# A change to a kernel

A Trainium2 kernel in Tile. Each change is traced through the code before it is run; then its result is given, and at the end why.

## The inputs

From the reference program:

~~~python
kernel_name = 'mk_seq_postln_d2_jaxref_r8_99eb1a'
~~~

The reference program's inputs, by name, type and shape:

~~~text
L0_attn_x: float32 [2, 1024, 128]
L0_attn_Wq: float32 [512, 128]
L0_attn_Wk: float32 [512, 128]
L0_attn_Wv: float32 [1024, 128]
L0_attn_Wg: float32 [1024, 128]
L0_attn_Wo: float32 [128, 1024]
L0_attn_gn_weight: float32 [1024]
L0_attn_gn_bias: float32 [1024]
L0_ffn_norm1_w: float32 [128]
L0_ffn_norm2_w: float32 [128]
L0_ffn_Wq: float32 [128, 128]
L0_ffn_Wdkv: float32 [64, 128]
L0_ffn_Wuk: float32 [128, 64]
L0_ffn_Wuv: float32 [128, 64]
L0_ffn_Wo: float32 [128, 128]
L0_ffn_ln_g: float32 [64]
L0_ffn_ln_b: float32 [64]
L0_ffn_gate_w: float32 [4, 128]
L0_ffn_gate_b: float32 [4]
L0_ffn_W1: float32 [4, 512, 128]
L0_ffn_b1: float32 [4, 512]
L0_ffn_W2: float32 [4, 128, 512]
L0_ffn_b2: float32 [4, 128]
L1_attn_Wq: float32 [128, 128]
L1_attn_bq: float32 [128]
L1_attn_Wk: float32 [128, 128]
L1_attn_bk: float32 [128]
L1_attn_Wv: float32 [128, 128]
L1_attn_bv: float32 [128]
L1_attn_Wo: float32 [128, 128]
L1_ffn_weight: float32 [128, 128]
~~~

## The kernel

This version passes the check below.

~~~python
from contextlib import ExitStack
import concourse.bass as bass
import concourse.tile as tile
from concourse import mybir
from concourse.masks import make_causal_mask, make_identity
from concourse._compat import with_exitstack
F32 = mybir.dt.float32
AF = mybir.ActivationFunctionType
ALU = mybir.AluOpType
AX = mybir.AxisListType
PSUM = bass.MemoryType.PSUM
P = 128
B, T = 2, 1024
BT = 512
NB = T // BT
NC = BT // P
RH, RD, RV = 8, 64, 128
NG, GH, HD = 4, 4, 8
HW = 32
ONE, NEG0, NEG1 = 8, 9, 10
NE, FF = 4, 512
NF = FF // P
NEG = -1.0e9
NH = NG * GH
VW = HD + 1
VN = (NH - 1) * VW + HW
AHEAD = 11
def _columns(*parts):
    at, out = 0, {}
    for name, n in parts:
        out[name] = (at, n)
        at += n
    return out, at
R_CONST, R_CONST_N = _columns(
    ("cs", 2 * T), ("decay", RH * P), ("gq", RH // 2 * P), ("gk", RH), ("gc", RH // 2)
)
R_W, R_W_N = _columns(
    ("wq", 512), ("wqs", 512), ("wk", 512), ("wks", 512), ("wg", 1024), ("wv", 1024), ("wo", 1024)
)
COLS, COLS_N = _columns(
    ("gn_w", RH), ("gn_b", RH), ("norm1", 1), ("norm2", 1), ("ln_g", 1), ("ln_b", 1),
    ("b1", NE * NF), ("bq", NG), ("bk", NG),
    ("one", 1), ("q_first", 1), ("q_last", 1), ("k_first", 1), ("k_last", 1),
)
M_W, M_W_N = _columns(
    ("wq", 512), ("wqs", 512), ("wdkv", 64), ("wo", 128), ("gate", NE), ("w1", NE * FF), ("w2", NE * FF)
)
M_K, M_K_N = _columns(("wuk", 512), ("wuks", 512), ("wuv", 128))
L_W, L_W_N = _columns(("wq", 512), ("wk", 512), ("wv", 128), ("wo", 128), ("wt", 128))
ROWS, ROWS_N = _columns(("b2", NE * P), ("gate_b", NE), ("bv", P))
@with_exitstack
def block_kernel(
    ctx: ExitStack,
    tc: tile.TileContext,
    x: bass.AP,
    r_const: bass.AP,
    r_w: bass.AP,
    cols: bass.AP,
    m_const: bass.AP,
    m_w: bass.AP,
    m_k: bass.AP,
    l_w: bass.AP,
    rows: bass.AP,
    out: bass.AP,
):
    nc = tc.nc
    const = ctx.enter_context(tc.tile_pool(name="const", bufs=1))
    keep = ctx.enter_context(tc.tile_pool(name="keep", bufs=1))
    small = ctx.enter_context(tc.tile_pool(name="small", bufs=4))
    pools = {}
    def open_banks(stack):
        pools["ps"] = stack.enter_context(tc.tile_pool(name="ps", bufs=3, space=PSUM))
        pools["po"] = stack.enter_context(tc.tile_pool(name="po", bufs=2, space=PSUM))
    def wide(name):
        return pools["ps"].tile([P, 2, BT], F32, tag="wide", name=name)
    def bank(name):
        return pools["po"].tile([P, BT], F32, tag="bank", name=name)
    def mm(o, lhsT, rhs, start=True, stop=True):
        nc.tensor.matmul(o, lhsT, rhs, start=start, stop=stop)
    ident = const.tile([P, P], F32, name="ident")
    make_identity(nc, ident)
    causal = const.tile([P, BT], F32, name="causal")
    nc.gpsimd.memset(causal, 0.0)
    make_causal_mask(nc, causal[:, BT - P :], mask_val=-1.0e30)
    nhalf = const.tile([P, 16], F32, name="nhalf")
    nc.gpsimd.memset(nhalf, -0.5)
    ones = const.tile([P, P], F32, name="ones")
    nc.gpsimd.memset(ones, 1.0)
    rank = const.tile([P, NE], F32, name="rank")
    for e in range(NE):
        nc.gpsimd.memset(rank[:, e : e + 1], float(NE - e))
    def dims(j):
        return slice(j * HW, j * HW + HD)
    def dense_rows(j):
        return slice(j * HD * NG, (j + 1) * HD * NG)
    cols_sb = const.tile([P, COLS_N], F32, name="cols_sb")
    nc.scalar.dma_start(out=cols_sb, in_=cols)
    def col(name, i=0, rows_=P):
        at, _ = COLS[name]
        return cols_sb[:rows_, at + i : at + i + 1]
    def rstd(var, n, eps, mult=1.0):
        r = small.tile([P, n], F32, tag=f"rstd{n}", name="rstd")
        nc.gpsimd.tensor_scalar(r, var, mult, eps, ALU.mult, ALU.add)
        nc.gpsimd.tensor_tensor(r, r, nhalf[:, :n], ALU.pow)
        return r
    def moments(parts):
        n = len(parts)
        st = small.tile([P, n, 6], F32, tag=f"st{n}", name="st")
        mv = small.tile([P, n, 2], F32, tag=f"mv{n}", name="mv")
        for i, part in enumerate(parts):
            nc.vector.bn_stats(st[:, i, :], part)
            nc.vector.bn_aggr(mv[:, i, :], st[:, i, :])
        return mv
    def normalize(outs, parts, eps):
        mv = moments(parts)
        r = rstd(mv[:, :, 1], len(parts), eps)
        for i, (o, part) in enumerate(zip(outs, parts)):
            nc.vector.tensor_scalar(
                o, part, mv[:, i, 0:1], r[:, i : i + 1], ALU.subtract, ALU.mult
            )
    x1 = [[keep.tile([P, NC, P], F32, name=f"x1_{b}_{k}") for k in range(NB)] for b in range(B)]
    with ExitStack() as rc:
        rps = rc.enter_context(tc.tile_pool(name="rps", bufs=2, space=PSUM))
        rpo = rc.enter_context(tc.tile_pool(name="rpo", bufs=2, space=PSUM))
        racc = rc.enter_context(tc.tile_pool(name="racc", bufs=1, space=PSUM))
        rconst = rc.enter_context(tc.tile_pool(name="rconst", bufs=1))
        two = rc.enter_context(tc.tile_pool(name="r2", bufs=2))
        x_sb = {}
        def load_x(m):
            t = two.tile([P, NC, P], F32, tag="x", name=f"x_{m}", bufs=3)
            nc.sync.dma_start(
                out=t, in_=x[m * BT : (m + 1) * BT, :].rearrange("(c p) d -> p c d", p=P)
            )
            x_sb[m] = t
        load_x(0)
        rw = {}
        for i, (name, (at, n)) in enumerate(R_W.items()):
            rw[name] = rconst.tile([P, n], F32, name=f"r_{name}")
            (nc.sync, nc.scalar)[i % 2].dma_start(out=rw[name], in_=r_w[:, at : at + n])
            if i == 1:
                cs = rconst.tile([P, 2, T], F32, name="r_cs")
                at, n = R_CONST["cs"]
                cs_in = r_const[:, at : at + n].rearrange("p (a t) -> p a t", a=2)
                nc.gpsimd.dma_start(out=cs[:, :, :P], in_=cs_in[:, :, :P])
                at = n
                rest = rconst.tile([P, R_CONST_N - n], F32, name="r_rest")
                nc.gpsimd.dma_start(out=rest, in_=r_const[:, at:])
                nc.gpsimd.dma_start(out=cs[:, :, P:], in_=cs_in[:, :, P:])
        def load(src, pack, n_rows, engine, prefix):
            got = {}
            for name, (at, n) in pack.items():
                got[name] = const.tile([n_rows, n], F32, name=f"{prefix}_{name}")
                engine.dma_start(out=got[name], in_=src[:, at : at + n])
            return got
        mcs = const.tile([P, 2 * T], F32, name="mcs")
        for j in range(GH):
            nc.sync.dma_start(
                out=mcs[dense_rows(j), :],
                in_=m_const[dims(j), :].unsqueeze(1).to_broadcast([HD, NG, 2 * T]),
            )
        mw = load(m_w, {n: M_W[n] for n in M_W if n not in ("w1", "w2")}, P, nc.sync, "m")
        mk = load(m_k, M_K, 64, nc.sync, "mk")
        lw = load(l_w, L_W, P, nc.sync, "l")
        for got, names in ((mw, ("wq", "wqs")), (mk, ("wuk", "wuks")), (lw, ("wq", "wk"))):
            for name in names:
                full = got[name].rearrange("p (g j w) -> p j w g", j=GH, w=HW)
                dense = const.tile([full.shape[0], P], F32, name=f"dense_{name}_{len(got)}")
                nc.gpsimd.tensor_copy(
                    dense.rearrange("p (j d g) -> p j d g", j=GH, d=HD), full[:, :, :HD, :]
                )
                got[name] = dense
        bias = {}
        for name in ("bq", "bk"):
            at, _ = COLS[name]
            bias[name] = const.tile([P, 1], F32, name=f"dense_{name}")
            for j in range(GH):
                nc.scalar.dma_start(out=bias[name][dense_rows(j), :], in_=cols[dims(j), at : at + NG])
        rowb = const.tile([P, ROWS_N], F32, name="rowb")
        nc.gpsimd.dma_start(out=rowb, in_=rows.partition_broadcast(P))
        def row(name):
            at, n = ROWS[name]
            return rowb[:, at : at + n]
        def const_of(name):
            at, n = R_CONST[name]
            at -= R_CONST["cs"][1]
            return rest[:, at : at + n]
        decay = const_of("decay")
        gq = const_of("gq").rearrange("p (g t) -> p g t", g=RH // 2)
        gk = const_of("gk")
        gc = const_of("gc")
        wo = rw["wo"].rearrange("p (h f) -> p h f", h=RH)
        wv = rconst.tile([P, RH, RV], F32, name="r_wvc")
        def center():
            mean = rconst.tile([P, RH], F32, name="r_mean")
            wv_in = rw["wv"].rearrange("p (h v) -> p h v", h=RH)
            nc.vector.tensor_reduce(mean, wv_in, AX.X, ALU.add)
            nc.vector.tensor_scalar(mean, mean, 1.0 / RV, None, ALU.mult)
            nc.vector.tensor_tensor(
                wv, wv_in, mean.unsqueeze(2).to_broadcast([P, RH, RV]), ALU.subtract
            )
        wv_rows = wv.rearrange("p h v -> p (h v)")
        RG = RH // 2
        n_chunks = B * T // P
        per_seq = T // P
        def rwide(name):
            return rps.tile([P, 2, RG, P], F32, tag="rwide", name=name)
        def rbank(name):
            return rpo.tile([P, BT], F32, tag="rbank", name=name)
        xT, qT, kT, qd, sg, v, res, mv, pout, state, on = ({} for _ in range(11))
        def transpose_x(n):
            m, c = divmod(n, NC)
            if c == 0 and m + 1 < B * NB:
                load_x(m + 1)
            tp = rbank("xT_ps")
            nc.tensor.transpose(tp[:, :P], x_sb[m][:, c, :], ident)
            xT[n] = two.tile([P, P], F32, tag="xT", name="xT", bufs=3)
            nc.scalar.copy(xT[n], tp[:, :P])
        def rotary(n, w, ws, dst, tag):
            pr = rwide("pr")
            for i, name in enumerate((w, ws)):
                for g in range(RG):
                    mm(pr[:, i, g, :], rw[name][:, g * P : (g + 1) * P], xT[n])
            at = n % per_seq * P
            tt = two.tile([P, 2, RG, P], F32, tag="rope", name="rope")
            nc.vector.tensor_tensor(
                tt, pr, cs[:, :, at : at + P].unsqueeze(2).to_broadcast([P, 2, RG, P]), ALU.mult
            )
            dst[n] = two.tile([P, RG, P], F32, tag=tag, name=tag)
            nc.gpsimd.tensor_tensor(dst[n], tt[:, 0], tt[:, 1], ALU.add)
        def decayed_q(n):
            qd[n] = two.tile([P, RG, P], F32, tag="qd", name="qd")
            nc.gpsimd.tensor_tensor(qd[n], qT[n], gq, ALU.mult)
        def gate(n):
            pg = rwide("pg")
            for h in range(RH):
                mm(pg[:, h % 2, h // 2, :], rw["wg"][:, h * P : (h + 1) * P], xT[n])
            sg[n] = two.tile([P, 2, RG, P], F32, tag="sg", name="sg")
            nc.scalar.activation(sg[n], pg, AF.Silu)
        def values(n):
            pv = rwide("pv")
            for i in range(2):
                mm(
                    pv[:, i].rearrange("p g v -> p (g v)"), xT[n],
                    wv_rows[:, i * BT : (i + 1) * BT],
                )
            v[n] = two.tile([P, RH, RV], F32, tag="v", name="v")
            nc.scalar.copy(v[n].rearrange("p h v -> p (h v)"), pv.rearrange("p a g v -> p (a g v)"))
        def opens(n):
            return n % per_seq == 0
        def scores(n):
            psc = rwide("psc")
            for g in range(RG):
                for a in range(2):
                    rws = slice(a * RD, (a + 1) * RD)
                    mm(psc[:, a, g, :], kT[n][rws, g, :], qT[n][rws, g, :])
            sm = two.tile([P, 2, RG, P], F32, tag="sm", name="sm")
            nc.vector.tensor_tensor(
                sm.rearrange("p a g t -> p (a g t)"), psc.rearrange("p a g t -> p (a g t)"),
                decay, ALU.mult,
            )
            pout[n] = racc.tile([P, 2, RG, P], F32, tag="pout", name="pout")
            if not opens(n):
                for g in range(RG):
                    for a in range(2):
                        rws = slice(a * RD, (a + 1) * RD)
                        nc.tensor.matmul(
                            pout[n][:, a, g, :], qd[n][rws, g, :], state[n - 1][rws, g, :],
                            start=g == 0, stop=False, skip_group_check=True,
                        )
            return sm
        def keys_by_token(n):
            pk = rbank("pk")
            for g in range(RG):
                nc.tensor.transpose(pk[:, g * P : (g + 1) * P], kT[n][:, g, :], ident)
            kd = two.tile([P, RH, RD], F32, tag="kd", name="kd")
            nc.vector.tensor_tensor(
                kd,
                pk.rearrange("p (h d) -> p h d", h=RH),
                gk.unsqueeze(2).to_broadcast([P, RH, RD]),
                ALU.mult,
            )
            return kd
        def weighted(n, sm):
            for g in range(RG):
                for a in range(2):
                    nc.tensor.matmul(
                        pout[n][:, a, g, :], sm[:, a, g, :], v[n][:, 2 * g + a, :],
                        start=opens(n) and g == 0, stop=True, skip_group_check=True,
                    )
        def carry(n, kd):
            pst = rbank("pst")
            for h in range(RH):
                g, a = divmod(h, 2)
                mm(pst[a * RD : (a + 1) * RD, g * P : (g + 1) * P], kd[:, h, :], v[n][:, h, :])
            new = two.tile([P, RG, RV], F32, tag="state", name="state")
            flat_new = new.rearrange("p g v -> p (g v)")
            if opens(n):
                nc.vector.tensor_copy(flat_new, pst)
            else:
                old = two.tile([P, RG, RV], F32, tag="old", name="old")
                nc.gpsimd.tensor_tensor(
                    old, state[n - 1], gc.unsqueeze(2).to_broadcast([P, RG, RV]), ALU.mult
                )
                nc.vector.tensor_tensor(flat_new, pst, old.rearrange("p g v -> p (g v)"), ALU.add)
            state[n] = new
        def group_norm(n):
            sq = two.tile([P, 2, RG, P], F32, tag="sq", name="sq")
            nc.scalar.activation(sq, pout[n], AF.Square)
            ss = small.tile([P, RH], F32, tag="ss8", name="ss8")
            nc.vector.tensor_reduce(
                ss, sq.rearrange("p a g v -> p (a g) v"), AX.X, ALU.add
            )
            return rstd(ss, RH, 1e-5, 1.0 / RV)
        def normal(n, r):
            on[n] = two.tile([P, 2, RG, P], F32, tag="on", name="on")
            nc.vector.tensor_tensor(
                on[n], pout[n],
                r.rearrange("p (a g) -> p a g", a=2).unsqueeze(3).to_broadcast([P, 2, RG, P]),
                ALU.mult,
            )
        def gated(n):
            pt = rwide("pt")
            for a in range(2):
                for g in range(RG):
                    nc.tensor.transpose(pt[:, a, g, :], on[n][:, a, g, :], ident)
            og = two.tile([P, 2, RG, P], F32, tag="og", name="og")
            return pt, og
        def affine(n, pt, og, heads):
            for i in heads:
                a, g = divmod(i, RG)
                h = 2 * g + a
                nc.scalar.activation(
                    og[:, a, g, :], pt[:, a, g, :], AF.Identity, bias=col("gn_b", h), scale=col("gn_w", h)
                )
        def output(n, og):
            py = rbank("py")
            for i in range(RH):
                a, g = divmod(i, RG)
                mm(py[:, :P], og[:, a, g, :], wo[:, 2 * g + a, :], start=i == 0, stop=i == RH - 1)
            m, c = divmod(n, NC)
            if c == 0:
                res[m] = two.tile([P, NC, P], F32, tag="res", name="res")
                mv[m] = small.tile([P, NC, 2], F32, tag="mv4", name="mv4")
            nc.vector.tensor_tensor(res[m][:, c, :], py[:, :P], x_sb[m][:, c, :], ALU.add)
            st = small.tile([P, 6], F32, tag="st", name="st")
            nc.vector.bn_stats(st, res[m][:, c, :])
            nc.vector.bn_aggr(mv[m][:, c, :], st)
            return (m, rstd(mv[m][:, :, 1], NC, 1e-5)) if c == NC - 1 else None
        def layer_norm(m, r):
            b, k = divmod(m, NB)
            for c in range(NC):
                nc.vector.tensor_scalar(
                    x1[b][k][:, c, :], res[m][:, c, :], mv[m][:, c, 0:1], r[:, c : c + 1],
                    ALU.subtract, ALU.mult,
                )
        with tc.manual_schedule():
            transpose_x(0)
            rotary(0, "wq", "wqs", qT, "qT")
            rotary(0, "wk", "wks", kT, "kT")
            transpose_x(1)
            decayed_q(0)
            gate(0)
            center()
            values(0)
            block = None
            for n in range(n_chunks + 1):
                now, nxt, before = n < n_chunks, n + 1 < n_chunks, n > 0
                keeps = now and not opens(n + 1)
                if now:
                    sm = scores(n)
                    if keeps:
                        kd = keys_by_token(n)
                if before:
                    pt, og = gated(n - 1)
                    affine(n - 1, pt, og, range(4))
                if now:
                    weighted(n, sm)
                    if keeps:
                        carry(n, kd)
                    r = group_norm(n)
                if nxt:
                    rotary(n + 1, "wq", "wqs", qT, "qT")
                if before:
                    affine(n - 1, pt, og, range(4, RH))
                    nc.vector.tensor_tensor(og, og, sg[n - 1], ALU.mult)
                if n + 2 < n_chunks:
                    transpose_x(n + 2)
                if nxt:
                    rotary(n + 1, "wk", "wks", kT, "kT")
                    decayed_q(n + 1)
                    gate(n + 1)
                if now:
                    normal(n, r)
                if block:
                    layer_norm(*block)
                    block = None
                if before:
                    block = output(n - 1, og)
                if nxt:
                    values(n + 1)
            layer_norm(*block)
    late = ctx.enter_context(tc.tile_pool(name="late", bufs=1))
    for i, name in enumerate(("w1", "w2")):
        at, n = M_W[name]
        mw[name] = late.tile([P, n], F32, name=f"m_{name}")
        (nc.sync, nc.scalar)[i].dma_start(out=mw[name], in_=m_w[:, at : at + n])
    v_aug = [late.tile([P, T // P, VN], F32, name=f"v_aug_{b}") for b in range(B)]
    def v_heads(b):
        return v_aug[b][:, :, : NH * VW].rearrange("p t (h w) -> p t h w", w=VW)
    for b in range(B):
        nc.gpsimd.memset(v_aug[b], 0.0)
        nc.gpsimd.memset(v_heads(b)[:, :, :, HD : HD + 1], 1.0)
    zeros = late.tile([P, T], F32, name="zeros")
    nc.gpsimd.memset(zeros, 0.0)
    m_pad = [late.tile([P, NC, GH, HW], F32, name=f"m_pad_{i}") for i in range(2)]
    for t in m_pad:
        nc.gpsimd.memset(t, 0.0)
    o_tok = [[late.tile([P, NC, P], F32, name=f"o_tok_{b}_{k}") for k in range(NB)] for b in range(B)]
    x2 = [[late.tile([P, NC, P], F32, name=f"x2_{b}_{k}") for k in range(NB)] for b in range(B)]
    def transposed(src, name):
        tp = bank(name)
        for c in range(NC):
            nc.tensor.transpose(tp[:, c * P : (c + 1) * P], src[:, c, :], ident)
        return tp
    def rmsnorm_T(work, src, weight):
        sq = work.tile([P, NC, P], F32, tag="tmp", name="sq")
        nc.gpsimd.tensor_tensor(sq, src, src, ALU.mult)
        ss = small.tile([P, NC], F32, tag="ss", name="ss")
        nc.vector.tensor_reduce(ss, sq, AX.X, ALU.add)
        r = rstd(ss, NC, 1e-6, 1.0 / P)
        xn = work.tile([P, NC, P], F32, tag="xn", name="xn")
        nc.gpsimd.tensor_tensor(xn, src, r.unsqueeze(2).to_broadcast([P, NC, P]), ALU.mult)
        tp = transposed(xn, "xn_ps")
        xnT = work.tile([P, BT], F32, tag="xnT", name="xnT")
        nc.vector.tensor_scalar(xnT, tp, weight, None, ALU.mult)
        return xnT
    def attention(qT, kT, masked, scale):
        stack = ExitStack()
        ring = stack.enter_context(tc.tile_pool(name="ring", bufs=1, space=PSUM))
        work = stack.enter_context(tc.tile_pool(name="awork", bufs=2))
        esp = stack.enter_context(tc.tile_pool(name="es", bufs=3))
        turn = [0]
        def slot(name):
            turn[0] += 1
            return ring.tile([P, BT], F32, tag=f"b{turn[0] % 8}", name=name)
        def hrows(j):
            return slice(j * HW, (j + 1) * HW)
        steps = [(b, k, g) for b in range(B) for k in range(NB) for g in range(NG)]
        s_items, t_items = [], []
        for i, (b, k, g) in enumerate(steps):
            if masked:
                s_items += [(i, c, half, BT) for half in range(k) for c in range(NC)]
                s_items += [(i, c, k, (c + 1) * P) for c in reversed(range(NC))]
                t_items += [(i, kt, max(0, kt * P - k * BT)) for kt in range((k + 1) * NC)]
            else:
                s_items += [(i, c, half, BT) for half in range(NB) for c in range(NC)]
                t_items += [(i, kt, 0) for kt in range(T // P)]
        s_last = {it[0]: n for n, it in enumerate(s_items)}
        t_last = {it[0]: n for n, it in enumerate(t_items)}
        parts, es, sums = {}, {}, {}
        def score(item, heads):
            i, c, half, n = item
            b, k, g = steps[i]
            q, kk = qT[b][:, g, :], kT[b][:, g, :]
            tok = slice(k * BT + c * P, k * BT + (c + 1) * P)
            if i not in parts:
                parts[i] = small.tile([P, NC, GH, NB], F32, tag="parts", name="parts")
            got = []
            for j in heads:
                sc = slot("sc")
                rws = hrows(j)
                mm(sc[:, :n], q[rws, tok], kk[rws, half * BT : half * BT + n])
                got.append((j, sc))
            return got
        def maxima(item, got):
            i, c, half, n = item
            k = steps[i][1]
            for j, sc in got:
                part = parts[i][:, c, j, half : half + 1]
                if masked and half == k:
                    spare = work.tile([P, BT], F32, tag="spare", name="spare")
                    nc.vector.tensor_tensor_reduce(
                        out=spare[:, :n], in0=sc[:, :n], in1=causal[:, BT - n :], scale=1.0,
                        scalar=-3.0e38, op0=ALU.add, op1=ALU.max, accum_out=part,
                    )
                else:
                    nc.vector.tensor_reduce(part, sc[:, :n], AX.X, ALU.max)
        def shifts(i):
            k = steps[i][1]
            n_half = k + 1 if masked else NB
            nc.vector.tensor_reduce(
                m_pad[i % 2][:, :, :, ONE], parts[i][:, :, :, :n_half], AX.X, ALU.max, negate=True
            )
        def enter(i):
            b, k, g = steps[i]
            tp = slot("m_ps")
            src = m_pad[i % 2].rearrange("p c j w -> p c (j w)")
            for c in range(NC):
                nc.tensor.transpose(tp[:, c * P : (c + 1) * P], src[:, c, :], ident)
            blk = qT[b][:, g, k * BT : (k + 1) * BT]
            nc.vector.tensor_tensor(blk, tp, blk, ALU.add)
        def shifted(n_item, heads):
            i, kt, lo = t_items[n_item]
            b, k, g = steps[i]
            q, kk = qT[b][:, g, :], kT[b][:, g, :]
            n = BT - lo
            if n_item not in es:
                es[n_item] = esp.tile([P, GH, BT], F32, tag="es", name="es")
            got = []
            for j in heads:
                sct = slot("sct")
                rws = hrows(j)
                mm(sct[:, :n], kk[rws, kt * P : (kt + 1) * P], q[rws, k * BT + lo : (k + 1) * BT])
                got.append((j, sct))
            return got
        def exps(n_item, got):
            i, kt, lo = t_items[n_item]
            n = BT - lo
            for j, sct in got:
                nc.scalar.activation(es[n_item][:, j, :n], sct[:, :n], AF.Exp, scale=scale)
        def bar(n_item):
            i, kt, lo = t_items[n_item]
            if masked and kt * P >= steps[i][1] * BT:
                d = es[n_item][:, :, :P]
                nc.gpsimd.affine_select(
                    out=d, in_=d, pattern=[[0, GH], [1, P]], compare_op=ALU.is_ge, fill=0.0,
                    base=0, channel_multiplier=-1,
                )
        def product(n_item):
            i, kt, lo = t_items[n_item]
            b, k, g = steps[i]
            acc = slot("acc")
            for j in range(GH):
                at = (g * GH + j) * VW
                mm(acc[hrows(j), lo:], v_aug[b][:, kt, at : at + HW], es[n_item][:, j, : BT - lo])
            if kt == 0:
                sums[i] = work.tile([P, BT], F32, tag="oT", name="oT")
                nc.scalar.copy(sums[i], acc)
            else:
                part = work.tile([P, BT], F32, tag="part", name="part")
                nc.scalar.copy(part[:, lo:], acc[:, lo:])
                nc.gpsimd.tensor_tensor(sums[i][:, lo:], sums[i][:, lo:], part[:, lo:], ALU.add)
        def finish(i):
            b, k, g = steps[i]
            tp = slot("o_ps")
            for c in range(NC):
                nc.tensor.transpose(tp[:, c * P : (c + 1) * P], sums[i][:, c * P : (c + 1) * P], ident)
            tp = tp.rearrange("p (h w) -> p h w", w=HW)
            rec = small.tile([P, NC * GH], F32, tag="rec", name="rec")
            nc.vector.reciprocal(rec, tp[:, :, ONE])
            nc.vector.tensor_tensor(
                o_tok[b][k][:, :, g * GH * HD : (g + 1) * GH * HD].rearrange(
                    "p c (j d) -> p c j d", d=HD
                ),
                tp[:, :, :HD].rearrange("p (c j) d -> p c j d", c=NC),
                rec.rearrange("p (c j) -> p c j", c=NC).unsqueeze(3).to_broadcast([P, NC, GH, HD]),
                ALU.mult,
            )
        n_items = len(s_items)
        with tc.manual_schedule():
            for tick in range(n_items + AHEAD + 4):
                si = tick if tick < n_items else None
                ti = tick - AHEAD if 0 <= tick - AHEAD < n_items else None
                for s_heads, t_heads in (((0, 1), (2, 3)), ((2, 3), (0, 1))):
                    got_s = score(s_items[si], s_heads) if si is not None else ()
                    got_t = shifted(ti, t_heads) if ti is not None else ()
                    if si is not None:
                        maxima(s_items[si], got_s)
                    if ti is not None:
                        exps(ti, got_t)
                if ti is not None:
                    bar(ti)
                if si is not None and s_last[s_items[si][0]] == si:
                    shifts(s_items[si][0])
                ai = tick - AHEAD - 1
                if 0 <= ai < n_items:
                    product(ai)
                si = tick - 1
                if 0 <= si < n_items and s_last[s_items[si][0]] == si:
                    enter(s_items[si][0])
                ai = tick - AHEAD - 3
                if 0 <= ai < n_items and t_last[t_items[ai][0]] == ai:
                    finish(t_items[ai][0])
        stack.close()
    def project(work, src, w, name):
        tp = transposed(src, f"{name}T_ps")
        oT = work.tile([P, BT], F32, tag="oT", name=f"{name}T")
        nc.vector.tensor_copy(oT, tp)
        py = bank(f"{name}_ps")
        for c in range(NC):
            mm(py[:, c * P : (c + 1) * P], oT[:, c * P : (c + 1) * P], w)
        return py
    def flat(t):
        return t.rearrange("p c d -> p (c d)")
    def padding(qT, kT, barred):
        for g in range(NG):
            q, k = qT[:, g, :], kT[:, g, :]
            nc.gpsimd.memset(q, 0.0)
            nc.scalar.activation(k, zeros, AF.Identity, bias=col("one"))
            if barred:
                for t, at, name in (
                    (q, 0, "q_first"), (q, T - 1, "q_last"), (k, 0, "k_first"), (k, T - 1, "k_last"),
                ):
                    nc.gpsimd.tensor_tensor(t[:, at : at + 1], t[:, at : at + 1], col(name), ALU.add)
    def spread(dst, blk, dense):
        for j in range(GH):
            nc.sync.dma_start(out=dst[dims(j), :, blk], in_=dense[dense_rows(j), :])
    def mla_inputs(work, b, qT, kT):
        for k in range(NB):
            blk = slice(k * BT, (k + 1) * BT)
            xnT = rmsnorm_T(work, x1[b][k], col("norm1"))
            if k == 0:
                padding(qT, kT, False)
            pl = bank("pl")
            for c in range(NC):
                mm(pl[:, c * 64 : (c + 1) * 64], xnT[:, c * P : (c + 1) * P], mw["wdkv"])
            lat = work.tile([P, NC, 64], F32, tag="lat", name="lat")
            normalize(
                [lat[:, c, :] for c in range(NC)],
                [pl[:, c * 64 : (c + 1) * 64] for c in range(NC)],
                1e-5,
            )
            tp = bank("lat_ps")
            for c in range(NC):
                nc.tensor.transpose(tp[:64, c * P : (c + 1) * P], lat[:, c, :], ident)
            latT = work.tile([64, BT], F32, tag="latT", name="latT")
            nc.vector.tensor_scalar(
                latT, tp[:64, :], col("ln_g", 0, 64), col("ln_b", 0, 64), ALU.mult, ALU.add
            )
            pv = bank("mpv")
            for c in range(NC):
                mm(pv[:, c * P : (c + 1) * P], latT[:, c * P : (c + 1) * P], mk["wuv"])
            nc.scalar.copy(
                v_heads(b)[:, k * NC : (k + 1) * NC, :, :HD],
                pv.rearrange("p (c h d) -> p c h d", c=NC, d=HD),
            )
            for dst, w, ws, src in (
                (qT, mw["wq"], mw["wqs"], xnT), (kT, mk["wuk"], mk["wuks"], latT)
            ):
                pr = wide("mpr")
                mm(pr[:, 0, :], w, src)
                mm(pr[:, 1, :], ws, src)
                tt = work.tile([P, 2, BT], F32, tag="mrope", name="mrope")
                nc.vector.tensor_tensor(
                    tt, pr, mcs.rearrange("p (a t) -> p a t", a=2)[:, :, blk], ALU.mult
                )
                dense = work.tile([P, BT], F32, tag="dense", name="dense", bufs=4)
                nc.vector.tensor_tensor(dense, tt[:, 0, :], tt[:, 1, :], ALU.add)
                spread(dst, blk, dense)
    def experts(work, b, k, xa):
        xnT = rmsnorm_T(work, xa, col("norm2"))
        pg = bank("pgate")
        for c in range(NC):
            mm(pg[:, c * NE : (c + 1) * NE], xnT[:, c * P : (c + 1) * P], mw["gate"])
        lg = small.tile([P, NC, NE], F32, tag="lg", name="lg")
        nc.vector.tensor_tensor(
            lg,
            pg[:, : NC * NE].rearrange("p (c e) -> p c e", e=NE),
            row("gate_b").unsqueeze(1).to_broadcast([P, NC, NE]),
            ALU.add,
        )
        top = small.tile([P, NC], F32, tag="top", name="top")
        oh = small.tile([P, NC, NE], F32, tag="oh", name="oh")
        top_b = top.unsqueeze(2).to_broadcast([P, NC, NE])
        nc.vector.tensor_reduce(top, lg, AX.X, ALU.max)
        nc.vector.tensor_tensor(oh, lg, top_b, ALU.is_equal)
        nc.vector.tensor_tensor(oh, oh, rank.unsqueeze(1).to_broadcast([P, NC, NE]), ALU.mult)
        top2 = small.tile([P, NC], F32, tag="top2", name="top2")
        nc.vector.tensor_reduce(top2, oh, AX.X, ALU.max)
        nc.vector.tensor_tensor(oh, oh, top2.unsqueeze(2).to_broadcast([P, NC, NE]), ALU.is_equal)
        acc = work.tile([P, NC, P], F32, tag="res", name="moe_acc")
        nc.gpsimd.tensor_tensor(acc, x1[b][k], xa, ALU.add)
        for e in range(NE):
            hT = work.tile([P, NF, BT], F32, tag="hT", name="hT")
            for f in range(0, NF, 2):
                ph = wide("ph")
                for i in range(2):
                    at = e * FF + (f + i) * P
                    mm(ph[:, i, :], mw["w1"][:, at : at + P], xnT)
                bias = [col("b1", e * NF + f + i) for i in range(2)]
                nc.scalar.activation(hT[:, f, :], ph[:, 0, :], AF.Relu, bias=bias[0])
                nc.vector.tensor_scalar(hT[:, f + 1, :], ph[:, 1, :], bias[1], 0.0, ALU.add, ALU.max)
            py = bank("pmoe")
            for c in range(NC):
                for f in range(NF):
                    at = (e * NF + f) * P
                    mm(
                        py[:, c * P : (c + 1) * P], hT[:, f, c * P : (c + 1) * P],
                        mw["w2"][:, at : at + P], start=f == 0, stop=f == NF - 1,
                    )
            ye = work.tile([P, NC, P], F32, tag="tmp", name="ye")
            nc.vector.tensor_tensor(
                ye,
                py.rearrange("p (c d) -> p c d", c=NC),
                row("b2")[:, e * P : (e + 1) * P].unsqueeze(1).to_broadcast([P, NC, P]),
                ALU.add,
            )
            nc.gpsimd.tensor_tensor(ye, ye, oh[:, :, e : e + 1].to_broadcast([P, NC, P]), ALU.mult)
            nc.gpsimd.tensor_tensor(acc, acc, ye, ALU.add)
        normalize(
            [x2[b][k][:, c, :] for c in range(NC)], [acc[:, c, :] for c in range(NC)], 1e-5
        )
    def heads_tiles(pool, name):
        return [pool.tile([P, NG, T], F32, name=f"{name}_{b}") for b in range(B)]
    with ExitStack() as mc:
        qk = mc.enter_context(tc.tile_pool(name="mqk", bufs=1))
        qT, kT = heads_tiles(qk, "mqT"), heads_tiles(qk, "mkT")
        with ExitStack() as ic:
            open_banks(ic)
            work = ic.enter_context(tc.tile_pool(name="mwork", bufs=2))
            for b in range(B):
                mla_inputs(work, b, qT[b], kT[b])
        attention(qT, kT, True, HD**-0.5)
    with ExitStack() as ec:
        open_banks(ec)
        work = ec.enter_context(tc.tile_pool(name="ework", bufs=2))
        for b in range(B):
            for k in range(NB):
                py = project(work, o_tok[b][k], mw["wo"], "mo")
                xa = work.tile([P, NC, P], F32, tag="xa", name="xa")
                nc.vector.tensor_tensor(flat(xa), py, flat(x1[b][k]), ALU.add)
                experts(work, b, k, xa)
    w3 = late.tile([P, P], F32, name="w3")
    below = late.tile([P, P], F32, name="below")
    sc3 = late.tile([P, 3], F32, name="sc3")
    def ternary():
        wt = lw["wt"]
        rs = small.tile([P, 1], F32, tag="rs", name="rs")
        nc.vector.tensor_reduce(rs, wt, AX.X, ALU.add, apply_absolute_value=True)
        pw = bank("pw")
        mm(pw[:, :1], ones, rs)
        nc.vector.tensor_scalar(sc3[:, 0:1], pw[:, :1], 1.0 / (P * P), 1e-5, ALU.mult, ALU.max)
        nc.vector.tensor_scalar(sc3[:, 1:2], sc3[:, 0:1], 0.5, None, ALU.mult)
        nc.vector.tensor_scalar(sc3[:, 2:3], sc3[:, 0:1], -0.5, None, ALU.mult)
        nc.vector.tensor_scalar(w3, wt, sc3[:, 1:2], sc3[:, 0:1], ALU.is_gt, ALU.mult)
        nc.vector.tensor_scalar(below, wt, sc3[:, 2:3], sc3[:, 0:1], ALU.is_lt, ALU.mult)
        nc.vector.tensor_tensor(w3, w3, below, ALU.subtract)
    def attn_inputs(work, b, qT, kT):
        for k in range(NB):
            blk = slice(k * BT, (k + 1) * BT)
            tp = transposed(x2[b][k], "x2_ps")
            x2T = work.tile([P, BT], F32, tag="xnT", name="x2T")
            nc.vector.tensor_copy(x2T, tp)
            if k == 0:
                padding(qT, kT, True)
            pv = bank("lpv")
            for c in range(NC):
                mm(pv[:, c * P : (c + 1) * P], x2T[:, c * P : (c + 1) * P], lw["wv"])
            for c in range(NC):
                nc.vector.tensor_tensor(
                    v_heads(b)[:, k * NC + c, :, :HD],
                    pv[:, c * P : (c + 1) * P].rearrange("p (h d) -> p h d", d=HD),
                    row("bv").rearrange("p (h d) -> p h d", d=HD),
                    ALU.add,
                )
            pr = wide("lpr")
            mm(pr[:, 0, :], lw["wq"], x2T)
            mm(pr[:, 1, :], lw["wk"], x2T)
            for i, (dst, name) in enumerate(((qT, "bq"), (kT, "bk"))):
                dense = work.tile([P, BT], F32, tag="dense", name="dense", bufs=4)
                nc.scalar.activation(dense, pr[:, i, :], AF.Identity, bias=bias[name])
                spread(dst, blk, dense)
    with ExitStack() as ac:
        qk = ac.enter_context(tc.tile_pool(name="lqk", bufs=1))
        qT, kT = heads_tiles(qk, "lqT"), heads_tiles(qk, "lkT")
        with ExitStack() as ic:
            open_banks(ic)
            work = ic.enter_context(tc.tile_pool(name="lwork", bufs=2))
            ternary()
            for b in range(B):
                attn_inputs(work, b, qT[b], kT[b])
        attention(qT, kT, False, HD**-0.5)
    with ExitStack() as oc:
        open_banks(oc)
        work = oc.enter_context(tc.tile_pool(name="owork", bufs=2))
        for b in range(B):
            for k in range(NB):
                py = project(work, o_tok[b][k], lw["wo"], "lo")
                r3 = work.tile([P, NC, P], F32, tag="r3", name="r3")
                nc.vector.tensor_tensor(flat(r3), py, flat(x2[b][k]), ALU.add)
                x3 = work.tile([P, NC, P], F32, tag="x3", name="x3")
                normalize([x3[:, c, :] for c in range(NC)], [r3[:, c, :] for c in range(NC)], 1e-5)
                py = project(work, x3, w3, "lf")
                r4 = work.tile([P, NC, P], F32, tag="r4", name="r4")
                nc.vector.tensor_tensor(flat(r4), py, flat(x3), ALU.add)
                ob = work.tile([P, NC, P], F32, tag="ob", name="ob")
                normalize([ob[:, c, :] for c in range(NC)], [r4[:, c, :] for c in range(NC)], 1e-5)
                at = b * T + k * BT
                nc.sync.dma_start(
                    out=out[at : at + BT, :].rearrange("(c p) d -> p c d", p=P), in_=ob
                )
def _rotary(n_pos, half):
    import numpy as np
    f4 = np.float32
    inv = (f4(1.0) / np.power(f4(10000.0), np.arange(half, dtype=f4) / f4(half))).astype(f4)
    ang = np.arange(n_pos, dtype=f4)[:, None] * inv[None, :]
    return np.cos(ang, dtype=f4), np.sin(ang, dtype=f4)
def _constants():
    import numpy as np
    f4 = np.float32
    c, s = _rotary(T, RD // 2)
    cs = np.zeros((2, RD // 32, 2, 32, T), f4)
    cs[0] = c.T
    cs[1, :, 0] = -s.T
    cs[1, :, 1] = s.T
    cs = cs.reshape(2, P, T).transpose(1, 0, 2)
    gamma = 1.0 - np.exp2(-5.0 - np.arange(RH, dtype=np.float64))
    n = np.arange(P)
    rel = n[None, :] - n[:, None]
    scale = RD**-0.5
    decay = np.where(rel >= 0, gamma[:, None, None] ** np.maximum(rel, 0), 0.0) * scale
    decay = decay.reshape(RH // 2, 2, P, P).transpose(2, 1, 0, 3)
    gq = gamma[:, None] ** (n + 1.0) * scale
    gq = np.broadcast_to(gq.reshape(RH // 2, 2, 1, P), (RH // 2, 2, RD, P))
    gq = gq.reshape(RH // 2, P, P).transpose(1, 0, 2)
    gk = gamma[None, :] ** (P - 1.0 - n)[:, None]
    gc = np.repeat((gamma**P).reshape(RH // 2, 2).T, RD, axis=0)
    r_const = np.concatenate([a.reshape(P, -1).astype(f4) for a in (cs, decay, gq, gk, gc)], axis=1)
    c, s = _rotary(T, HD // 2)
    m = np.zeros((2, GH, HW, T), f4)
    m[0, :, : HD // 2] = m[0, :, HD // 2 : HD] = c.T
    m[1, :, : HD // 2] = -s.T
    m[1, :, HD // 2 : HD] = s.T
    m_const = m.reshape(2, P, T).transpose(1, 0, 2).reshape(P, 2 * T)
    marks = np.zeros((GH, HW, 5), f4)
    marks[:, ONE, 0] = 1.0
    marks[:, NEG0, 1] = 1.0
    marks[:, NEG1, 2] = 1.0
    marks[:, NEG1, 3] = NEG * HD**0.5
    marks[:, NEG0, 4] = NEG * HD**0.5
    return r_const, m_const, marks.reshape(P, 5)
def _laid_out(i):
    import numpy as np
    f4 = np.float32
    def swapped(w, heads):
        return w.reshape(heads, 2, -1, w.shape[1])[:, ::-1].reshape(w.shape)
    def padded(w):
        out = np.zeros((w.shape[0], NG * GH, HW), f4)
        out[:, :, :HD] = w.reshape(w.shape[0], NG * GH, HD)
        return out.reshape(w.shape[0], NG * GH * HW)
    def joined(pack, n, parts):
        out = np.zeros((next(iter(parts.values())).shape[0], n), f4)
        for name, (at, w) in pack.items():
            p = parts[name]
            out[: p.shape[0], at : at + w] = p.reshape(p.shape[0], w)
        return out
    r_const, m_const, marks = _constants()
    a = {k[8:]: v for k, v in i.items() if k.startswith("L0_attn_")}
    m = {k[7:]: v for k, v in i.items() if k.startswith("L0_ffn_")}
    b = {k[8:]: v for k, v in i.items() if k.startswith("L1_attn_")}
    r_w = joined(R_W, R_W_N, {
        "wq": a["Wq"].T, "wqs": swapped(a["Wq"], RH).T, "wk": a["Wk"].T, "wks": swapped(a["Wk"], RH).T,
        "wg": a["Wg"].T, "wv": a["Wv"].T,
        "wo": a["Wo"].T.reshape(RH, P, P).transpose(1, 0, 2),
    })
    m_w = joined(M_W, M_W_N, {
        "wq": padded(m["Wq"].T), "wqs": padded(swapped(m["Wq"], NG * GH).T),
        "wdkv": m["Wdkv"].T, "wo": m["Wo"].T, "gate": m["gate_w"].T,
        "w1": m["W1"].transpose(2, 0, 1),
        "w2": m["W2"].reshape(NE, P, NF, P).transpose(3, 0, 2, 1),
    })
    m_k = joined(M_K, M_K_N, {
        "wuk": padded(m["Wuk"].T), "wuks": padded(swapped(m["Wuk"], NG * GH).T), "wuv": m["Wuv"].T,
    })
    l_w = joined(L_W, L_W_N, {
        "wq": padded(b["Wq"].T), "wk": padded(b["Wk"].T), "wv": b["Wv"].T, "wo": b["Wo"].T,
        "wt": i["L1_ffn_weight"].T,
    })
    cols = joined(COLS, COLS_N, {
        "gn_w": a["gn_weight"].reshape(RH, P).T, "gn_b": a["gn_bias"].reshape(RH, P).T,
        "norm1": m["norm1_w"][:, None], "norm2": m["norm2_w"][:, None],
        "ln_g": m["ln_g"][:, None], "ln_b": m["ln_b"][:, None],
        "b1": m["b1"].reshape(NE * NF, P).T,
        "bq": padded(b["bq"][None]).reshape(NG, P).T, "bk": padded(b["bk"][None]).reshape(NG, P).T,
        "one": marks[:, 0:1], "q_first": marks[:, 1:2], "q_last": marks[:, 2:3],
        "k_first": marks[:, 3:4], "k_last": marks[:, 4:5],
    })
    rows = joined(ROWS, ROWS_N, {
        "b2": m["b2"].reshape(1, -1), "gate_b": m["gate_b"][None], "bv": b["bv"][None],
    })[0]
    return {
        "x": a["x"].reshape(B * T, P), "r_const": r_const, "r_w": r_w, "cols": cols,
        "m_const": m_const, "m_w": m_w, "m_k": m_k, "l_w": l_w, "rows": rows,
    }
def kernel(**inputs):
    import numpy as np
    import concourse.bacc as bacc
    from concourse.bass_utils import run_bass_kernel_spmd
    laid = _laid_out({k: np.asarray(v) for k, v in inputs.items()})
    nc = bacc.Bacc("TRN2", target_bir_lowering=False, num_devices=1)
    arrays, args = {}, []
    for name, a in laid.items():
        arrays[f"in_{name}"] = np.ascontiguousarray(a)
        args.append(nc.dram_tensor(f"in_{name}", a.shape, F32, kind="ExternalInput").ap())
    args.append(nc.dram_tensor("out_0", (B * T, P), F32, kind="ExternalOutput").ap())
    with tile.TileContext(nc) as tc:
        block_kernel(tc, *args)
    r = run_bass_kernel_spmd(nc, [arrays], core_ids=[0])
    return r.results[0]["out_0"].reshape(B, T, P)
~~~

## The check

Each version is built for the chip and then run in the instruction-level simulator with its race detector on. The run must end, and the outputs must be finite and agree with the reference within bounds. A version can fail by a data race, a semaphore race, a deadlock, NaN or inf, wrong values, a read of memory that it has not written, or a refusal by the build. The simulator fills memory that was never written with NaN and refuses most reads of bytes that still belong to an earlier tile. Tile gives a tile its slot at its first write; tiles of one tag take their slots in the order in which the code first writes them, while other ready work may be reordered; a deadlock over slots is found when the kernel is built. The race detector takes semaphore waits and drains, with what follows from them, as order. Queue order serves between TensorE's matmuls and transposes, except in the row-tile case below; on another engine it does not order a compute instruction's write after an earlier compute instruction's read, whatever the distance. It also counts as data races, when nothing orders them, two engines on one PSUM bank and 32-partition quadrant, reads included; two matmuls from different row tiles of one tiling mode into one bank and quadrant; and two Pool instructions in which different Q7 cores both read or both write the same 16 partitions, the cores being counted from each operand's start partition. A wait on an engine's compute instruction covers its earlier compute instructions. Most reads of SBUF or PSUM bytes last written under another tensor's name are refused, padding included.

## Change 1, to the kernel above

~~~diff
--- before.py
+++ after.py
@@ -161,25 +161,28 @@
         mw = load(m_w, {n: M_W[n] for n in M_W if n not in ("w1", "w2")}, P, nc.sync, "m")
         mk = load(m_k, M_K, 64, nc.sync, "mk")
         lw = load(l_w, L_W, P, nc.sync, "l")
-        for got, names in ((mw, ("wq", "wqs")), (mk, ("wuk", "wuks")), (lw, ("wq", "wk"))):
-            for name in names:
-                full = got[name].rearrange("p (g j w) -> p j w g", j=GH, w=HW)
-                dense = const.tile([full.shape[0], P], F32, name=f"dense_{name}_{len(got)}")
-                nc.gpsimd.tensor_copy(
-                    dense.rearrange("p (j d g) -> p j d g", j=GH, d=HD), full[:, :, :HD, :]
-                )
-                got[name] = dense
         bias = {}
         for name in ("bq", "bk"):
             at, _ = COLS[name]
             bias[name] = const.tile([P, 1], F32, name=f"dense_{name}")
             for j in range(GH):
-                nc.scalar.dma_start(out=bias[name][dense_rows(j), :], in_=cols[dims(j), at : at + NG])
+                nc.sync.dma_start(out=bias[name][dense_rows(j), :], in_=cols[dims(j), at : at + NG])
         rowb = const.tile([P, ROWS_N], F32, name="rowb")
         nc.gpsimd.dma_start(out=rowb, in_=rows.partition_broadcast(P))
         def row(name):
             at, n = ROWS[name]
             return rowb[:, at : at + n]
+        def dense_weights():
+            for got, names, prefix in (
+                (mw, ("wq", "wqs"), "m"), (mk, ("wuk", "wuks"), "m"), (lw, ("wq", "wk"), "l")
+            ):
+                for name in names:
+                    full = got[name].rearrange("p (g j w) -> p j w g", j=GH, w=HW)
+                    dense = const.tile([full.shape[0], P], F32, name=f"{prefix}_dense_{name}")
+                    nc.gpsimd.tensor_copy(
+                        dense.rearrange("p (j d g) -> p j d g", j=GH, d=HD), full[:, :, :HD, :]
+                    )
+                    got[name] = dense
         def const_of(name):
             at, n = R_CONST[name]
             at -= R_CONST["cs"][1]
@@ -214,7 +217,7 @@
             tp = rbank("xT_ps")
             nc.tensor.transpose(tp[:, :P], x_sb[m][:, c, :], ident)
             xT[n] = two.tile([P, P], F32, tag="xT", name="xT", bufs=3)
-            nc.scalar.copy(xT[n], tp[:, :P])
+            nc.vector.tensor_copy(xT[n], tp[:, :P])
         def rotary(n, w, ws, dst, tag):
             pr = rwide("pr")
             for i, name in enumerate((w, ws)):
@@ -398,6 +401,8 @@
                     block = output(n - 1, og)
                 if nxt:
                     values(n + 1)
+                if n == 1:
+                    dense_weights()
             layer_norm(*block)
     late = ctx.enter_context(tc.tile_pool(name="late", bufs=1))
     for i, name in enumerate(("w1", "w2")):
~~~

### Trace

1. The hunks in order, without judgement.
 - The block that copies six projection weights into dense tiles leaves the setup code. It touched `const` tiles of [128 or 64, 128] F32.
 - The eight bias loads move from `nc.scalar` to `nc.sync`, with the same slices.
 - `dense_weights()` is defined with the same copies. Names change from `dense_{name}_{len(got)}` to `m_dense_…` and `l_dense_…`.
 - In `transpose_x`, `nc.scalar.copy(xT[n], tp[:, :P])` becomes `nc.vector.tensor_copy`. It reads PSUM tag `rbank` and writes SBUF tag `xT`.
 - `dense_weights()` is called once, at `n == 1`, inside `tc.manual_schedule()`.

2. Does each consumer still find a dense tile? The call sits in `for n in range(n_chunks + 1)` with n_chunks = 2·1024/128 = 16, so n = 1 occurs exactly once. Readers are `mw["wq"], mw["wqs"]`, `mk["wuk"], mk["wuks"]` in `mla_inputs` and `lw["wq"]`, `lw["wk"]` in `attn_inputs`. Both functions are called after the `rc` stack ends. No line in the retention loop reads these entries; it uses `rw[...]`. The dictionary swap `got[name] = dense` is therefore in place before the first read.

3. Names and slots. Pool `const` has bufs=1. Old names: `mw` holds wq, wqs, wdkv, wo, gate (five entries), and `lw` holds wq, wk, wv, wo, wt (also five), so `dense_wq_5` appeared twice. If a name stands as the tag, the second writer had to wait for the first tile's last use in the MLA phase. Inside a fixed-order block such a wait would stop the Pool queue before that last use could be issued. Does that remain? The new names are m_dense_wq, m_dense_wqs, m_dense_wuk, m_dense_wuks, l_dense_wq, l_dense_wk: six distinct names. They also differ from `m_wq`, `mk_wuk`, `l_wq`, and the bias names `dense_bq`, `dense_bk`. No copy waits for a slot, and the suspicion closes on the prefix.

4. Space. At most one more 128·4 = 512-byte slot. The attention phase looks largest. const: 512+2048+64+512+16+196+8192+4880+4608+5632+3072+8+2576 = 32316. keep: 8192. late, with w3 and below counted: 16384+10688+4096+4096+8192+8192+1024 = 52672. qT and kT: 65536. awork 12288, es 24576. The sum is 195580 bytes, plus roughly 2.8 KB for `small`. The Trainium skill gives about 208 KiB usable, 212992 bytes; more than 14 KB remains. The retention phase holds rconst about 39 KB and `two` about 94 KB, clearly less in total.

5. Operands of the moved copies. Source `full[:, :, :HD, :]` is [p, 4, 8, 4]; destination is `p (j d g)` with 4·8·4 = 128 columns, so each dense tile is fully written. Rows are 128, or 64 for `mk`. Both are SBUF, so GpSimd is legal. All operands start at partition 0, so core k touches its own 16 partitions in each copy and in neighbouring Pool work such as `decayed_q` or the `rstd` calls. Sources are DMA-written by `load(...)`, in the same tiles under the same names, and tracked as a RAW dependency. Nothing unwritten is read.

6. Could the Pool wait for these loads form a cycle? `dense_weights` at n=1 waits for sync-queue loads of `mw`, `mk`, `lw`. Those loads write fresh bufs=1 tiles and wait on no compute. In-loop sync work is `load_x`: x_1 at transpose_x(0), x_2 at transpose_x(4) (n=2), x_3 at transpose_x(8) (n=6). The x tag has three slots, so x_3 takes x_0's slot, whose last reader is `output(3)` at n=4, earlier than n=6. No weight load is written after that in the code, so no sync instruction the copies need sits behind a compute wait. Pool then continues with n=2's work; the result is delay only.

7. The bias loads. `bias[name][dense_rows(j), :]` is 32 rows by 1, and `cols[dims(j), at : at + NG]` is 8 by 4: 32 elements each, F32 to F32, no cast and no transpose. The skill's DMA page has SP and ACT both issuing HWDGE plain copies, so sync is as legal as scalar. For j = 0..3, rows 0–31, 32–63, 64–95, 96–127 are written, covering the tile. The reader, `activation(dense, pr[:, i, :], AF.Identity, bias=bias[name])`, is in `attn_inputs`, ordered by tracked dependency. Closed.

8. The xT copy on VectorE. It has one PSUM input [128,128] F32 and an SBUF output F32; the skill allows VectorE to read PSUM, and only one PSUM tensor is involved. Values are unchanged by a plain F32 copy. Engine-crossing waits are made by Tile for the new pair PE to DVE and DVE to PE.

9. Does moving it to VectorE close a loop over slots? Middle trip n=5. rbank order: pk(5), pst(5), xT_ps(7), py(4), two slots. xT_ps(7) takes pk's slot, read by the `kd` multiply, issued earlier on VectorE. py(4) takes pst's, read in `carry`, earlier. The next pk(6) takes xT_ps(7)'s slot, read by the new copy, earlier. The copy stands right after its transpose, and that transpose needs only `x_sb[1]`, `ident` and the rbank slot. VectorE's preceding instruction `tensor_tensor(og, og, sg[n - 1])` waits for the second `affine` half, which reads a `pt` already computed. No backward wait points to later code.

10. xT slots, three: xT[7] takes xT[4]'s. Readers of xT[4] are `rotary(4)`, `gate(4)`, `values(4)`, all issued by n=3. First trips: xT[0], xT[1], xT[2] are fresh. Last: n=13 writes xT[15], displacing xT[12], whose `values(12)` was at n=11. `keeps` is false at n=7 and n=15 (no pk, pst); then xT_ps(9) and py(6) at n=7 still take slots with earlier readers. The DVE write after PE reads is ordered by the slot's release wait.

11. PSUM bank conflicts: each rbank tile is [128, 512] F32, one 2 KiB bank. Totals are rps 2·2, rpo 2, racc 2, eight banks, so live tiles never share one. The copy reads after the transpose's completion, and the next PE write to that bank waits for the copy. Nothing unordered remains.

12. Weighing. Arithmetic is identical, names are distinct, every new wait points to earlier issued work, and space grows by at most 512 bytes. The riskiest new access is the Pool copy of `lw["wq"]` placed in the fixed-order block. The distinct name `l_dense_wq` keeps it from waiting on the MLA tile, and `load(l_w, …)` on a sync queue without compute waits supplies its source. The forecast is a pass.

Verdict before the run: it passes the check (chance of passing: 92 in 100).

### Result

The version passed the check. It also gave the right result on a Trainium2 chip.

## Why change 1 passed

A near version deadlocked:

~~~text
DeadlockException: Deadlock detected!
Tile x_3_1122 (needed by I-1123, InstDMACopy from kernel.py::131) is waiting for a slot of tag 'x' of pool 'r2' (bufs=3); all of that tag's slots are held by x_0_105, x_1_172, x_2_563.
Tile dense_wq_5_472 (needed by I-473, InstTensorCopy from kernel.py::180) is waiting for a slot of tag 'dense_wq_5' (without tag= or offset=, a tile's tag is its name) of pool 'const' (bufs=1); all of that tag's slots are held by dense_wq_5_464.
Tile pg_584 (needed by I-585, InstMatmult from kernel.py::79) is waiting for a slot of tag 'rwide' of pool 'rps' (bufs=2); all of that tag's slots are held by pr_545, pr_569.
[cut]
~~~

From that version to this one:

~~~diff
--- before.py
+++ after.py
@@ -167,5 +167,5 @@
             bias[name] = const.tile([P, 1], F32, name=f"dense_{name}")
             for j in range(GH):
-                nc.scalar.dma_start(out=bias[name][dense_rows(j), :], in_=cols[dims(j), at : at + NG])
+                nc.sync.dma_start(out=bias[name][dense_rows(j), :], in_=cols[dims(j), at : at + NG])
         rowb = const.tile([P, ROWS_N], F32, name="rowb")
         nc.gpsimd.dma_start(out=rowb, in_=rows.partition_broadcast(P))
@@ -174,8 +174,10 @@
             return rowb[:, at : at + n]
         def dense_weights():
-            for got, names in ((mw, ("wq", "wqs")), (mk, ("wuk", "wuks")), (lw, ("wq", "wk"))):
+            for got, names, prefix in (
+                (mw, ("wq", "wqs"), "m"), (mk, ("wuk", "wuks"), "m"), (lw, ("wq", "wk"), "l")
+            ):
                 for name in names:
                     full = got[name].rearrange("p (g j w) -> p j w g", j=GH, w=HW)
-                    dense = const.tile([full.shape[0], P], F32, name=f"dense_{name}_{len(got)}")
+                    dense = const.tile([full.shape[0], P], F32, name=f"{prefix}_dense_{name}")
                     nc.gpsimd.tensor_copy(
                         dense.rearrange("p (j d g) -> p j d g", j=GH, d=HD), full[:, :, :HD, :]
@@ -216,5 +218,5 @@
             nc.tensor.transpose(tp[:, :P], x_sb[m][:, c, :], ident)
             xT[n] = two.tile([P, P], F32, tag="xT", name="xT", bufs=3)
-            nc.scalar.copy(xT[n], tp[:, :P])
+            nc.vector.tensor_copy(xT[n], tp[:, :P])
         def rotary(n, w, ws, dst, tag):
             pr = rwide("pr")
~~~

The place most likely to break was the tag of the dense tiles. The message states the rule: "without tag= or offset=, a tile's tag is its name", and pool `const` has bufs=1.

In the near version the name was `dense_{name}_{len(got)}`. After `load`, `mw` has five entries (wq, wqs, wdkv, wo, gate) and `lw` has five (wq, wk, wv, wo, wt), so both wq copies got the tag dense_wq_5. The second, dense_wq_5_472, waited for dense_wq_5_464. That tile is read only in `mla_inputs`, traced after the retention loop. The copy stands inside `tc.manual_schedule()`, so later Pool work in the loop, such as `decayed_q`, likely stalled behind it. The x_3_1122 and pg_584 lines are then likely consequences.

`name=f"{prefix}_dense_{name}"` gives six distinct names, so no copy waits for a slot. In the kernel before the change the same collision stood outside the fixed-order block; likely the scheduler could let other ready work pass the waiting copy until the MLA readers were done.

The bias-queue and xT-copy edits do not touch that tag. The near version with the rename alone was not run.

The trace in hindsight. The forecast was right, and step 3 decided it: it counted five entries in each dictionary, found `dense_wq_5` twice, and closed it on the prefix. The near version's message confirms that collision.

Step 6 says "x_1 at transpose_x(0), x_2 at transpose_x(4) (n=2), x_3 at transpose_x(8) (n=6)". The code has `load_x(m + 1)` when c == 0, and those three are right; it then says "x_3 takes x_0's slot, whose last reader is `output(3)` at n=4, earlier than n=6", which also holds on recount. Its sentence "No weight load is written after that in the code" is too broad, since `w1` is loaded on `nc.sync` after the loop; the copies do not read `w1`, so the step's conclusion stands. 

Step 9 lists the rbank order and omits nothing that changes its closing. The pass settles the doubts on slots and queue waits in steps 6, 9 and 10.

To carry over. When allocations move into a fixed-order block, work out each untagged tile's name, since it is the tag, and check that no bufs=1 tag repeats while the earlier tile still has readers after the block.
